# A change to a kernel

A Trainium2 kernel in raw Bass. Each change is traced through the code before it is run; then its result is given, and at the end why.

## The inputs

From the reference program:

~~~python
kernel_name = 'mk_adaln_ffn_d2_seqx_r4_870a35'
~~~

The reference program's inputs, by name, type and shape:

~~~text
x: float32 [4, 512, 512]
fside_BxSxS_0: float32 [4, 512, 512]
cond_512: float32 [4, 128]
L0_cond_w: float32 [512]
L0_cond_u: float32 [512]
L0_ffn_gate_w: float32 [16, 512]
L0_ffn_w1: float32 [16, 352, 512]
L0_ffn_w2: float32 [16, 512, 352]
L0_ffn_w3: float32 [16, 352, 512]
L0_ffn_sw1: float32 [704, 512]
L0_ffn_sw2: float32 [512, 704]
L0_ffn_sw3: float32 [704, 512]
L1_cond_w: float32 [512]
L1_cond_u: float32 [512]
L1_ffn_w1: float32 [2048, 512]
L1_ffn_b1: float32 [2048]
L1_ffn_ln_g: float32 [2048]
L1_ffn_ln_b: float32 [2048]
L1_ffn_w2: float32 [512, 2048]
L1_ffn_b2: float32 [512]
~~~

## The kernel

This version passes the check below. Parts that the changes do not touch are left out, as marked.

~~~python
from contextlib import ExitStack
import concourse.bass as bass
from concourse import mybir
P = 128
F32 = mybir.dt.float32
F32R = mybir.dt.float32r
BF16 = mybir.dt.bfloat16
F16 = mybir.dt.float16
I32 = mybir.dt.int32
ALU = mybir.AluOpType
ACT = mybir.ActivationFunctionType
AX_X = mybir.AxisListType.X
B, T, C = 4, 512, 512
CK = C // P
TT = T // P
NT = B * TT
E, TOPK = 16, 2
F = 352
FT = 3
SF = 704
SFT = 6
INNER = 2048
IK = INNER // P
NBLK = (B * T * TOPK + E * (P - 1)) // P
# ... lines 25 to 33 left out
def ds(i, n=1):
    return bass.ds(i, n)
def f32(ap):
    return ap.bitcast(F32)
def build(nc, xT, kT, x, cond, wu, gate, sw13, sw2, w13, w2, wp, b1, lng, lnb, b2, out,
          xslots, yslots, yshared):
    with ExitStack() as ctx:
        base = nc.sbuf_base
        base += -base % 64
        top = [base]
        def region(nbytes):
            at = top[0]
            top[0] += nbytes + (-nbytes % 32)
            return at
        def at(name, shape, dt, offset):
# ... lines 49 to 54 left out
        def place(offset, tensors):
            got = []
            for name, shape, dt in tensors:
                got.append(at(name, shape, dt, offset))
                offset += size(shape, dt) + (-size(shape, dt) % 64)
            return got, offset
        def keep(name, shape, dt):
            return at(name, shape, dt, region(size(shape, dt)))
# ... lines 63 to 71 left out
        turn_after = keep("turn_after", [1, NBLK + 1], I32)
        turn = keep("turn", [1, NBLK + 1], I32)
# ... lines 74 to 77 left out
        A = region(2 * 4 * (2 * CK * SF + SFT * C))
        Bx = region(2 * 2 * CK * T * 4)
        Ch = region(2 * SFT * T * 4)
# ... lines 81 to 83 left out
        assert top[0] <= nc.sbuf_usable_end, (top[0], nc.sbuf_usable_end)
        ratio = at("ratio", [P, B * CK, T], F32, Bx)
        wq = at("wq", [P, NW, PIECE], BF16, W)
        w1q, w2q = wq[:, 0:NPIECE], wq[:, NPIECE:NW]
        y_sb = at("y_sb", [P, 2, C], F32, Y)
        def wait(eng, sem, value):
            if type(value) is not int or value > 0:
# ... lines 91 to 99 left out
        def wkv(s, bufs, ps_d):
            k_in, x_in, ev, uv, fw, bw, mixed = bufs
# ... lines 102 to 113 left out
            def prep_dve(dve, u):
                p = u % 2
                dve.wait_ge(s[f"k_in{p}"], landed(u))
                dve.tensor_scalar(ev[:, p, 1], k_in[:, p], 30.0, None, ALU.min).then_inc(s["k_clipped"], 1)
                dve.tensor_scalar(uv[:, p, 1], k_in[:, p], wu_sb[:, 1, u % CK:u % CK + 1], 30.0,
                                  ALU.add, ALU.min).then_inc(s["uk_clipped"], 1)
            def prep_exp(act, u):
                p = u % 2
                act.wait_ge(s["k_clipped"], u + 1)
                act.activation(ev[:, p, 1], ev[:, p, 1], ACT.Exp).then_inc(s["ek_ready"], 1)
                act.wait_ge(s["uk_clipped"], u + 1)
                act.activation(uv[:, p, 1], uv[:, p, 1], ACT.Exp).then_inc(s["eu_ready"], 1)
            def prep_x(act, u):
# ... lines 127 to 130 left out
                act.activation(x_in[:, p], x_in[:, p], ACT.Copy, bias=1.0).then_inc(s["ex"], 1)
# ... lines 132 to 134 left out
            def prep_pool(pool, u):
                p = u % 2
                pool.wait_ge(s["ek_ready"], u + 1)
                pool.tensor_tensor(ev[:, p, 0], ev[:, p, 1], k_in[:, p], ALU.mult).then_inc(s["ev_ready"], 1)
                pool.wait_ge(s["eu_ready"], u + 1)
                pool.tensor_tensor(uv[:, p, 0], uv[:, p, 1], k_in[:, p], ALU.mult).then_inc(s["uv_ready"], 1)
            def mix_scans(dve, u):
                p = u % 2
                held = ps_d[:, u:u + 1].to_broadcast([P, T])
                dve.wait_ge(s["ev_ready"], u + 1)
                wait(dve, s["mixed_ready"], u)
                for j in range(2):
                    dve.tensor_tensor_scan(fw[:, j], held, ev[:, p, j], 0.0,
                                           ALU.mult, ALU.add).then_inc(s["step"], 1)
                for j in range(2):
                    dve.tensor_tensor_scan(bw[:, j, ::-1], held, ev[:, p, j, ::-1], 0.0,
                                           ALU.mult, ALU.add).then_inc(s["step"], 1)
            def mix_rest(dve, u):
# ... lines 153 to 156 left out
                dve.scalar_tensor_tensor(out=fw[:, :, 0:T - 1], in0=bw[:, :, 1:T], scalar=d, in1=fw[:, :, 0:T - 1],
# ... lines 158 to 160 left out
                dve.tensor_tensor(fw[:], fw[:], uv[:, p], ALU.add).then_inc(s["step"], 1)
                dve.wait_ge(s["step"], steps * u + 6)
                dve.wait_ge(s["ex"], 2 * u + 2)
                dve.scalar_tensor_tensor(out=fw[:, 1], in0=fw[:, 1], scalar=1e-8, in1=x_in[:, p],
                                         op0=ALU.max, op1=ALU.mult).then_inc(s["step"], 1)
                dve.wait_ge(s["step"], steps * u + 7)
                dve.reciprocal(fw[:, 1], fw[:, 1]).then_inc(s["step"], 1)
# ... lines 168 to 170 left out
                dve.scalar_tensor_tensor(out=mixed[:, p], in0=fw[:, 0], scalar=unit_out[:, b, c:c + 1], in1=fw[:, 1],
# ... lines 172 to 174 left out
        wkv_bufs, _ = place(W, [
            ("k_in", [P, 2, T], F32), ("x_in", [P, 2, T], F32),
            ("ev", [P, 2, 2, T], F32),
            ("uv", [P, 2, 2, T], F32),
            ("fw", [P, 2, T], F32),
            ("bw", [P, 2, T], F32),
            ("mixed", [P, 2, T], F32)])
        held_over = ExitStack()
        ps_d = held_over.enter_context(nc.psum_tensor("ps_d", [P, B * CK], F32))
        load, load_k, prep_dve, prep_exp, prep_x, prep_act, prep_pool, mix_scans, mix_rest = wkv(sm, wkv_bufs, ps_d)
        with ExitStack() as st:
            s = Sems("c")
            (cond_sb, ea, tf, dfac, ofac), _ = place(A, [
# ... lines 188 to 237 left out
        tok = at("tok", [P, NT, C], F32, D)
        with ExitStack() as st:
            s = sm
            mixed = wkv_bufs[-1]
            (s13h, s13l, s2h, s2l), _ = place(A, [
                ("s13h", [P, 2, CK, SF], F32R), ("s13l", [P, 2, CK, SF], F32R),
                ("s2h", [P, SFT, C], F32R), ("s2l", [P, SFT, C], F32R)])
            (xh, xl), _ = place(Bx, [("xh", [P, 2, CK, T], F32R), ("xl", [P, 2, CK, T], F32R)])
            (hh, hl), _ = place(Ch, [("hh", [P, SFT, T], F32R), ("hl", [P, SFT, T], F32R)])
            stage = at("stage", [P, 4, SF], F32, D + 8 * C * 4)
            zero = at("zero", [P, C], F32, D + (NT - 1) * C * 4)
            CLEAR = 5
            raw = at("raw", [P, 2, PIECE], F32, D + 2 * TT * C * 4)
            junk2 = at("junk2", [P, PIECE], BF16, D + 3 * TT * C * 4)
            tables, tend = place(W, [
                ("below", [P, P], BF16), ("ones_b", [P, P], BF16), ("mask", [P, NT, E], BF16),
                ("index16", [P, E], F32), ("full", [P, NT], F32), ("block_no", [1, NBLK + 1], F32),
                ("top", [P, NT], F32), ("cand", [P, NT, E], F32), ("chosen", [P, TOPK, NT, E], F32),
# ... lines 256 to 264 left out
            gate_sb = at("gate_sb", [P, CK, E], F32, top[0])
            hbase = top[0] + CK * E * 4
            hf = at("hf", [P, 2, T], F32, hbase)
            th = at("th", [P, 2, T], F32, W + 36864)
            ps_t = st.enter_context(nc.psum_tensor("ps_t", [P, TT, P], F32))
            ps_l = st.enter_context(nc.psum_tensor("ps_l", [P, 512], F32))
            ps_u = st.enter_context(nc.psum_tensor("ps_u", [P, 2, 2, T], F32))
# ... lines 272 to 276 left out
            for f in range(SFT):
                rows = min(P, SF - f * P)
                pieces.append((sw2[f * P:f * P + rows], s2h[0:rows, f], s2l[0:rows, f], rows, C))
# ... lines 280 to 285 left out
            def _(sp):
                load(sp, 1)
                sp.dma_start(gate_sb[:], gate).then_inc(s["gate_in"], 16)
                for n, (src, _, _, rows, cols) in enumerate(pieces):
                    if n >= 4:
                        sp.wait_ge(s["piece_lo"], n - 3)
                    sp.dma_start(stage[0:rows, n % 4, 0:cols], src).then_inc(s[f"piece_in{n % 4}"], 16)
# ... lines 293 to 319 left out
            def _(pool):
                def x_lo(b, c):
                    u = CK * b + c
                    pool.wait_ge(s["x_hi"], u + 1)
                    pool.tensor_tensor(xl[:, b % 2, c], mixed[:, c % 2], f32(xh[:, b % 2, c]), ALU.subtract).then_inc(s["x_lo"], 1)
                def h_lo(b, f):
# ... lines 326 to 328 left out
                    pool.tensor_tensor(hl[0:r, f], hf[0:r, f % 2], f32(hh[0:r, f]), ALU.subtract).then_inc(s["h_lo"], 1)
# ... lines 330 to 347 left out
                def pieces_lo(c):
                    for n in range(cut[c], cut[c + 1]):
                        _, hi, lo, rows, cols = pieces[n]
                        pool.wait_ge(s["piece_hi"], n + 1)
                        pool.tensor_tensor(lo, stage[0:rows, n % 4, 0:cols], f32(hi), ALU.subtract).then_inc(s["piece_lo"], 1)
# ... lines 353 to 394 left out
            def _(act):
                def x_hi(b, c):
# ... lines 397 to 399 left out
                    act.activation(xh[:, b % 2, c], mixed[:, c % 2], ACT.Copy).then_inc(s["x_hi"], 1)
                def tokens(b, c):
# ... lines 402 to 405 left out
                    act.activation(tok[:, TT * b:TT * (b + 1), c * P:(c + 1) * P], ps_t[:], ACT.Copy).then_inc(s["tok_ready"], 1)
# ... lines 407 to 411 left out
                def h_hi(b, f):
# ... lines 413 to 415 left out
                    wait(act, s["down_done"], TT * b)
                    act.activation(hh[0:r, f], hf[0:r, f % 2], ACT.Copy).then_inc(s["h_hi"], 1)
                def evict(b, t):
                    y = TT * b + t
                    act.wait_ge(s["down_done"], y + 1)
                    wait(act, s[f"y_out{t % 2}"], 16 * (2 * b + t // 2))
                    act.activation(y_sb[:, t % 2], y_bank(b, t), ACT.Copy).then_inc(s["y_evicted"], 1)
# ... lines 423 to 426 left out
                def pieces_hi(c):
                    for n in range(cut[c], cut[c + 1]):
                        _, hi, _, rows, cols = pieces[n]
                        act.wait_ge(s[f"piece_in{n % 4}"], 16 * (n // 4 + 1))
                        act.activation(hi, stage[0:rows, n % 4, 0:cols], ACT.Copy).then_inc(s["piece_hi"], 1)
# ... lines 432 to 509 left out
            def _(dve):
# ... lines 511 to 529 left out
                def choose():
                    step(dve.tensor_reduce(top_[:], probs[:], AX_X, ALU.max))
                    dve.tensor_tensor(probs[:], probs[:], over_experts(top_[:]), ALU.subtract).then_inc(s["centred"], 1)
# ... lines 533 to 547 left out
                def place_rows():
# ... lines 549 to 554 left out
                    step(dve.tensor_tensor(first_[:], ends[:], blocks[:], ALU.subtract))
# ... lines 556 to 578 left out
                    step(dve.tensor_copy(turn[:], changes[:]))
                    step(dve.tensor_scalar(turn_after[:], changes[:], 1.0, None, ALU.add))
# ... lines 581 to 592 left out
                dve.tensor_copy(ps_d[:], decay[:, 0].rearrange("p b c -> p (b c)")).then_inc(s["held"], 1)
                dve.wait_ge(s["held"], 1)
# ... lines 595 to 634 left out
            def _(pe):
                def turn(b, c):
# ... lines 637 to 640 left out
                    for t in range(TT):
                        last = pe.transpose(ps_t[:, t], m[:, t * P:(t + 1) * P], ident[:])
                    last.then_inc(s["turned"], 1)
                    if c == 0:
                        wait(pe, s["logits_read"], b)
                    for t in range(TT):
                        last = pe.matmul(ps_lg[:, t], m[:, t * P:(t + 1) * P], gate_sb[:, c], start=(c == 0 and t == 0),
                                         stop=(c == CK - 1 and t == TT - 1), skip_group_check=True)
                    last.then_inc(s["mixed_read"], 1)
                def up_half(b, f, w):
                    n = SFT * b + f
                    r = rows_of(f)
                    if w == 0:
                        wait(pe, s["hidden"], n - 1)
                    if f == 0 and w == 0:
                        pe.wait_ge(s["x_lo"], CK * (b + 1))
                    for c in range(CK):
                        hi, lo = s13h[:, w, c, f * P:f * P + r], s13l[:, w, c, f * P:f * P + r]
                        for i, (l_, r_) in enumerate(((hi, xh), (hi, xl), (lo, xh))):
                            last = pe.matmul(ps_u[0:r, f % 2, w], l_, r_[:, b % 2, c], start=(c == 0 and i == 0),
                                             stop=(c == CK - 1 and i == 2))
                    if w == 1:
                        last.then_inc(s["up_done"], 1)
                def up(b, f):
                    for w in range(2):
                        up_half(b, f, w)
                def down(b, t):
                    y = TT * b + t
                    wait(pe, s["y_evicted"], y - 1 if b == B - 1 and t else y)
                    for f in range(SFT):
                        if t == 0:
                            pe.wait_ge(s["h_lo"], SFT * b + f + 1)
                        r = rows_of(f)
                        hi, lo = hh[0:r, f, t * P:(t + 1) * P], hl[0:r, f, t * P:(t + 1) * P]
                        for i, (l_, r_) in enumerate(((hi, s2h[0:r, f]), (hi, s2l[0:r, f]), (lo, s2h[0:r, f]))):
                            last = pe.matmul(y_bank(b, t), l_, r_, start=(f == 0 and i == 0),
                                             stop=(f == SFT - 1 and i == 2))
                    last.then_inc(s["down_done"], 1)
                def count():
                    pe.wait_ge(s["tok_ready"], NUNIT)
                    pe.wait_ge(s["logits_read"], B)
                    pe.wait_ge(s["tables"], 2)
                    pe.wait_ge(s["mask"], 1)
                    pe.wait_ge(s["abs_summed"], NW)
                    pe.matmul(ps_l[:, 64:64 + NW], ones[:], abs_sum, start=True, stop=True)
                    pe.matmul(ps_r, below[:], mask[:], start=True, stop=False, skip_group_check=True)
                    for t in range(NT - 1):
                        last = pe.matmul(ps_r[:, t + 1:NT], ones_b[:], mask[:, t].unsqueeze(1).to_broadcast([P, NT - 1 - t, E]),
                                         start=False, stop=t == NT - 2, skip_group_check=True)
                    for t in range(NT):
                        last = pe.matmul(ps_l[:, 0:E], ones_b[:], mask[:, t], start=t == 0, stop=t == NT - 1)
                    last.then_inc(s["ranked"], 1)
                pe.wait_ge(s["gate_in"], 16)
                for c in range(CK):
                    turn(0, c)
                pe.wait_ge(s["piece_lo"], len(pieces))
                for b in range(B):
                    up(b, 0)
                    if b:
                        down(b - 1, 0)
                    if b == B - 1:
                        count()
                    up_half(b, 1, 0)
                    if b:
                        down(b - 1, 1)
                    up_half(b, 1, 1)
                    if b:
                        down(b - 1, 2)
                    if b < B - 1:
                        turn(b + 1, 0)
                    up_half(b, 2, 0)
                    if b:
                        down(b - 1, 3)
                    up_half(b, 2, 1)
                    up(b, 3)
                    if b < B - 1:
                        turn(b + 1, 1)
                    up(b, 4)
                    if b < B - 1:
                        turn(b + 1, 2)
                    up(b, 5)
                    if b < B - 1:
                        turn(b + 1, 3)
                for t in range(TT):
                    down(B - 1, t)
        held_over.close()
        with ExitStack() as st:
            shared_out = [s["y_out0"], s["y_out1"]]
            s = Sems("e")
            NU, ND = CK, FT
# ... lines 731 to 745 stand in the diff
                ("piece0", [P, PIECE], F32)])
# ... lines 747 to 753 stand in the diff
            ps_h = st.enter_context(nc.psum_tensor("ps_h", [P, 4, P], F32))
            ps_1 = st.enter_context(nc.psum_tensor("ps_1", [P, 2, 512], F32))
            ps_3 = st.enter_context(nc.psum_tensor("ps_3", [P, 2, 512], F32))
            ps_o = st.enter_context(nc.psum_tensor("ps_o", [P, C], F32))
            ps_d = st.enter_context(nc.psum_tensor("ps_d1", [P, NUNIT], F32))
            block = st.enter_context(nc.Block())
            decay1 = decay[:, 1].rearrange("p b c -> p (b c)")
            out1 = unit_out[:].rearrange("p b c -> p (b c)")
            u1 = unit_u[:].rearrange("p b c -> p (b c)")
            winv1 = winv[:].rearrange("p l n -> p (l n)")
            assert NW == NUNIT
            k_units = kT.rearrange("b c p t -> (b c) p t")
            assert PER * NUNIT >= NBLK > PER * (NUNIT - 1)
            def rows(j):
                return min(P, F - j * P)
            def every_block(eng, body):
                R = 2 * PER
                held = {}
                for i in range(R):
                    body(i, i % 2, i // PER, i % PER, held, i)
                with eng.Fori(1, NBLK // R) as j:
                    held = {}
                    for i in range(R):
                        body(R * j + i, i % 2, 2 * j + i // PER, i % PER, held, i)
                held = {}
                for i in range(R * (NBLK // R), NBLK):
                    body(i, i % 2, i // PER, i % PER, held, i)
            def is_first(i):
                return type(i) is int and i == 0
# ... lines 783 to 789 stand in the diff
                follows = eng.value_load(more[0:1, ds(i)], min_val=0, max_val=1)
                with eng.If(follows > 0):
                    load_(i, eng.value_load(turns[0:1, ds(i)], min_val=0, max_val=E))
            @block.sync
            def _(sp):
                def expert_at(i):
                    return sp.value_load(next_expert[0:1, ds(i)], min_val=0, max_val=E - 1)
                def up_weights(i, n):
                    e = expert_at(i)
                    for j in range(NU):
                        if n is not None:
                            sp.wait_ge(*lo_count(n, j))
# ... lines 802 to 811 stand in the diff
                    sp.dma_start(rows_in[:, q], xslots[ds(i * P, P)]).then_inc(s[f"rows_in{q}"], 16)
                def k_load(u, p, first):
                    if not first:
                        sp.wait_ge(s["uv_ready"], u - 1)
                    sp.dma_start(k_in[:, p], k_units[ds(u)].rearrange("a p t -> p (a t)")).then_inc(s[f"k_in{p}"], 16)
                def piece_load(m, p, first):
                    if not first:
                        sp.wait_ge(s["ternary"], m - 1)
                    sp.dma_start(piece[p][:], wp[ds(m)].rearrange("a p n -> p (a n)")).then_inc(s[f"w_in{p}"], 16)
                def store(i, p):
                    sp.wait_ge(s["y_evicted"], i + 1)
# ... lines 823 to 829 stand in the diff
                        store(i - 3, 1 - p)
# ... lines 831 to 849 stand in the diff
                sp.wait_ge(s["y_out1"], 16 * (NBLK // 2))
            @block.gpsimd
            def _(pool):
                def split(i, n):
# ... lines 854 to 863 stand in the diff
            @block.scalar
            def _(act):
                def exps(u):
                    act.wait_ge(s["clipped"], 2 * u + 1)
                    act.activation(ev[:, 1], ev[:, 1], ACT.Exp).then_inc(s["exped"], 1)
                    act.wait_ge(s["clipped"], 2 * u + 2)
                    act.activation(uv[:, 1], uv[:, 1], ACT.Exp).then_inc(s["exped"], 1)
                def a_hi(i, p, two_before):
                    act.wait_ge(s["x_turned"], i + 1)
                    if two_before:
                        act.wait_ge(s["up_done"], i)
                    act.activation(ah[:, p], ps_x[:], ACT.Copy).then_inc(s["a_hi"], 1)
                def b_hi(i, p):
                    act.wait_ge(s["h_turned"], i + 1)
                    if type(i) is not int or i >= 2:
                        act.wait_ge(s["down_done"], i)
                    act.activation(bh[:, p], ps_h[:, 0:FT], ACT.Copy).then_inc(s["b_hi"], 1)
                def evict(i, p):
                    act.wait_ge(s["down_done"], i + 2)
                    if type(i) is not int or i >= 2:
                        act.wait_ge(s[f"y_out{p}"], 8 * (i - p))
                    else:
                        act.wait_ge(shared_out[p], 16 * NT // 2)
                    act.activation(y_sb[:, p], ps_o[:], ACT.Copy).then_inc(s["y_evicted"], 1)
                def split_up(n):
# ... lines 889 to 907 stand in the diff
                        act.wait_ge(s["rounded"], u + 1)
                    act.wait_ge(s["up_done"], i + 2)
                    if not is_first(i):
                        act.wait_ge(s["hidden"], i)
                    act.activation(gatev[:], ps_1[:, p, 0:F], ACT.Tanh, scale=0.5).then_inc(s["tanh"], 1)
                    if not is_first(i):
# ... lines 914 to 923 stand in the diff
                            split_up(n)
                    if part == PER - 1:
                        ternary(u, part_parity(p, part))
                        exps(u + 1)
                def ternary(m, p):
                    act.activation(wq[:, ds(m)].rearrange("p a n -> p (a n)"), piece[p][:], ACT.Copy,
                                   bias=-ROUND).then_inc(s["ternary"], 1)
                def part_parity(p, part):
# ... lines 932 to 938 stand in the diff
                evict(NBLK - 2, (NBLK - 2) % 2)
                act.wait_ge(s["rounded"], NW)
                ternary(NW - 1, (NW - 1) % 2)
                evict(NBLK - 1, (NBLK - 1) % 2)
            @block.vector
            def _(dve):
# ... lines 945 to 953 stand in the diff
                                             op0=ALU.add, op1=ALU.mult).then_inc(s["silu"], 1)
                    dve.wait_ge(s["silu"], i + 1)
                    if not is_first(i):
                        dve.wait_ge(s["h_turned"], i)
                    dve.scalar_tensor_tensor(out=hid[:, 0:F], in0=gatev[:], scalar=0.5, in1=ps_3[:, p, 0:F],
                                             op0=ALU.mult, op1=ALU.mult).then_inc(s["hidden"], 1)
                STEPS = 8
                def clip(u, p):
                    if not is_first(u):
                        dve.wait_ge(s["step"], STEPS * (u - 1) + 6)
                    dve.wait_ge(s[f"k_in{p}"], 8 * (u - p) + 16)
                    dve.tensor_scalar(ev[:, 1], k_in[:, p], 30.0, None, ALU.min).then_inc(s["clipped"], 1)
                    dve.tensor_scalar(uv[:, 1], k_in[:, p], u1[:, ds(u)], 30.0, ALU.add, ALU.min).then_inc(s["clipped"], 1)
                def scan(u, to, j, back):
                    d = ps_d[:, ds(u)].to_broadcast([P, T])
                    o, i_ = (to[:, j, ::-1], ev[:, j, ::-1]) if back else (to[:, j], ev[:, j])
                    dve.tensor_tensor_scan(o, d, i_, 0.0, ALU.mult, ALU.add).then_inc(s["step"], 1)
                def finish(u):
                    dve.wait_ge(s["step"], STEPS * u + 8)
                    dve.scalar_tensor_tensor(out=ratio[:, ds(u)].rearrange("p a t -> p (a t)"), in0=fw[:, 0],
                                             scalar=out1[:, ds(u)], in1=fw[:, 1],
                                             op0=ALU.mult, op1=ALU.mult).then_inc(s["ratio"], 1)
                def early(u, p, part):
                    if part == 0:
                        if not is_first(u):
                            finish(u - 1)
                        dve.wait_ge(s["exped"], 2 * u + 1)
                        dve.tensor_tensor(ev[:, 0], ev[:, 1], k_in[:, p], ALU.mult).then_inc(s["ev_ready"], 1)
                    if part == 1:
                        dve.wait_ge(s["step"], STEPS * u + 4)
                        dve.scalar_tensor_tensor(out=fw[:, :, 0:T - 1], in0=bw[:, :, 1:T], scalar=decay1[:, ds(u)],
                                                 in1=fw[:, :, 0:T - 1], op0=ALU.mult, op1=ALU.add).then_inc(s["step"], 1)
                        dve.wait_ge(s[f"w_in{p}"], 8 * (u - p) + 16)
                        dve.tensor_scalar(piece[p][:], piece[p][:], winv1[:, ds(u)], -1.0, ALU.mult, ALU.max).then_inc(s["scaled"], 1)
                    if part == 2:
                        dve.wait_ge(s["scaled"], u + 1)
                        dve.tensor_scalar(piece[p][:], piece[p][:], 1.0, ROUND, ALU.min, ALU.add).then_inc(s["rounded"], 1)
                        if type(u) is not int or u < NUNIT - 1:
                            clip(u + 1, 1 - p)
                def late(u, p, part):
                    if part == 0:
                        if not is_first(u):
                            dve.wait_ge(s["ratio"], u)
                        dve.wait_ge(s["ev_ready"], u + 1)
                        for to, back in ((fw, False), (bw, True)):
                            for j in range(2):
                                scan(u, to, j, back)
                    if part == 1:
                        dve.wait_ge(s["exped"], 2 * u + 2)
                        dve.tensor_tensor(uv[:, 0], uv[:, 1], k_in[:, p], ALU.mult).then_inc(s["uv_ready"], 1)
                        dve.wait_ge(s["uv_ready"], u + 1)
                        dve.wait_ge(s["step"], STEPS * u + 5)
                        dve.tensor_tensor(fw[:], fw[:], uv[:], ALU.add).then_inc(s["step"], 1)
                        dve.wait_ge(s["step"], STEPS * u + 6)
                        dve.tensor_scalar(fw[:, 1], fw[:, 1], 1e-8, None, ALU.max).then_inc(s["step"], 1)
                    if part == 2:
                        dve.wait_ge(s["step"], STEPS * u + 7)
                        dve.reciprocal(fw[:, 1], fw[:, 1]).then_inc(s["step"], 1)
                def body(i, p, u, part, held, at):
                    pu = (p - part) % 2
                    if not is_last(i):
# ... lines 1015 to 1022 stand in the diff
                a_lo(0, 0)
                dve.tensor_copy(ps_d[:], decay1).then_inc(s["held"], 1)
# ... lines 1025 to 1031 stand in the diff
            @block.tensor
            def _(pe):
                def turn_x(i, q, nth):
                    pe.wait_ge(s[f"rows_in{q}"], 16 * nth + 16)
                    if not is_first(i):
                        pe.wait_ge(s["a_lo"], i)
                    for c in range(CK):
                        last = pe.transpose(ps_x[:, c], rows_in[:, q, c * P:(c + 1) * P], ident[:])
                    last.then_inc(s["x_turned"], 1)
# ... lines 1041 to 1047 stand in the diff
                def up(i, p, n):
                    pe.wait_ge(s["a_lo"], i + 1)
                    for c in range(CK):
                        pe.wait_ge(*lo_count(n, c))
                        for w, ps in enumerate((ps_1, ps_3)):
                            hi, lo = (buffer(v, n, c)[:, w * F:(w + 1) * F] for v in (wuh, wul))
                            for k, (l_, r_) in enumerate(((ah, hi), (ah, lo), (al, hi))):
                                last = pe.matmul(ps[:, p, 0:F], l_[:, p, c], r_, start=(c == 0 and k == 0),
# ... lines 1056 to 1071 stand in the diff
                def body(i, p, u, part, held, at):
                    if not is_last(i):
                        turn_x(i + 1, (part + 1) % PER, u + (part + 1) // PER)
                    held[at] = turn_of(i)
                    up(i, p, held[at])
                    if not is_first(i):
                        turn_h(i - 1)
                    if type(i) is not int or i >= 2:
                        if at - 2 not in held:
                            held[at - 2] = turn_of(i - 2)
                        down(i - 2, p, held[at - 2])
                pe.wait_ge(s["up_done"], 1)
                turn_x(0, 0, 0)
                every_block(pe, body)
                down(NBLK - 2, (NBLK - 2) % 2, turn_of(NBLK - 2))
                turn_h(NBLK - 1)
                down(NBLK - 1, (NBLK - 1) % 2, turn_of(NBLK - 1))
        with ExitStack() as st:
            s = Sems("f")
            RING, LEAD = 4, 5
            groups = [(t, t + 2) for t in range(0, NT, 2)]
            group_of = {t: g for g, v in enumerate(groups) for t in range(*v)}
            STATS = 6
            (x1, hid5, pre, lng_sb, hq), end = place(A, [
                ("x1", [P, NT, C], F32), ("hid5", [P, 2, INNER], F32), ("pre", [P, INNER], F32),
                ("lng_sb", [P, INNER], F32), ("hq", [P, INNER], F16)])
            assert end <= Bx
            (lnb_sb, ya, yb, z1, brow, hqT, junk, sig), end = place(Ch, [
                ("lnb_sb", [P, INNER], F32), ("ya", [P, RING, C], F32), ("yb", [P, RING, C], F32),
                ("z1", [P, RING, C], F32), ("brow", [BR, INNER], F32R), ("hqT", [P, IK, P], BF16),
                ("junk", [P, 2, INNER], BF16), ("sig", [P, 2, C], F32)])
            assert end <= W
            (out_sb, xqT, xq, ident_h, wh, half), end = place(W + 32768, [
                ("out_sb", [P, 2, C], F32), ("xqT", [P, 2, CK, P], BF16), ("xq", [P, C], F16),
                ("ident_h", [P, P], F16), ("wh", [P, 1], F32), ("half", [P, NT], F32)])
            assert end <= Y
            (acols, arow, junk1), end = place(Y, [
                ("acols", [P, RING, BR], F32R), ("arow", [BR, 2, P], F32R), ("junk1", [P, C], BF16)])
            assert end <= top[0]
            names = ("ssq", "ms1", "rstd1", "amax1", "m1", "quant1", "halfalpha", "ia", "gsum", "negmu", "vsum", "msv",
                     "rstd", "amax2", "m2", "quant2", "hsum", "ms2", "r2", "beta")
            stats_, end = place(top[0], [(n, [P, NT], F32) for n in names])
            assert end <= nc.sbuf_usable_end
            (ssq, ms1, rstd1, amax1, m1, quant1, halfalpha, ia, gsum, negmu, vsum, msv,
             rstd, amax2, m2, quant2, hsum, ms2, r2, beta) = stats_
            braw = at("braw", [BR, INNER], F32, A + 4 * (NT * C + 2 * INNER))
            ps_i = st.enter_context(nc.psum_tensor("ps_i", [P, INNER], F32))
            ps_k = st.enter_context(nc.psum_tensor("ps_k", [P, IK // 2, P], F16))
            ps_z = st.enter_context(nc.psum_tensor("ps_z", [P, C], F32))
            ps_r = st.enter_context(nc.psum_tensor("ps_rt", [P, CK, P], F32))
            ps_m = st.enter_context(nc.psum_tensor("ps_m", [P, 512], F32))
            ps_a = ps_m[:, 0:P]
            ps_q = ps_m[:, 2 * P:4 * P].bitcast(F16).rearrange("p (c n) -> p c n", c=CK)
            block = st.enter_context(nc.Block())
            FIRST, LAST = -LEAD - 2, NT + 1
            def there(t):
                return 0 <= t < NT
            def nth(t):
                return t // RING + 1
            def col(v, t):
                return v[:, t:t + 1]
            def steps(step):
                for t in range(FIRST, LAST + 1):
                    step(t)
            @block.sync
            def _(sp):
                def base(t):
                    if t >= RING:
                        sp.wait_ge(s["summed"], 2 * (t - RING + 1))
                    sp.dma_start(x1[:, t], yshared[t]).then_inc(s[f"base_in{t % RING}"], 16)
                def store(t):
                    sp.wait_ge(s["out_ready"], t + 1)
                    sp.dma_start(out[t], out_sb[:, t % 2]).then_inc(s[f"out{t % 2}"], 16)
                for t in range(RING):
                    base(t)
                sp.dma_start(lng_sb[:], lng.to_broadcast([P, INNER])).then_inc(s["rows_in"], 16)
                sp.dma_start(lnb_sb[:], lnb.to_broadcast([P, INNER])).then_inc(s["rows_in"], 16)
                sp.wait_ge(s["filled"], 1)
                for r in (0, 32, 64):
                    sp.dma_start(braw[r:r + 1], b1).then_inc(s["b_in"], 16)
# ... lines 1152 to 1159 left out
            def _(pool):
                def gather(t):
                    p = t % RING
                    wait(pool, s["summed"], 2 * (t - RING + 1))
                    for k, dst in enumerate((ya, yb)):
# ... lines 1165 to 1197 left out
            def _(act):
                def turned_half(t, h):
                    act.wait_ge(s["h_turned"], 2 * t + h + 1)
                    wait(act, s["down_done"], t)
                    n = IK // 2
                    act.activation(hqT[:, h * n:(h + 1) * n], ps_k[:], ACT.Copy, bias=-ROUND16).then_inc(s["hqT"], 1)
                def step(t):
                    if t == FIRST + 1:
                        act.wait_ge(s["b_in"], 48)
                        act.activation(brow[:], braw[:], ACT.Copy, scale=0.5).then_inc(s["brow"], 1)
# ... lines 1208 to 1213 left out
                    if there(t - 1):
# ... lines 1215 to 1217 left out
                        act.activation(col(ms2, t - 1), col(hsum, t - 1), ACT.Copy, bias=EPS, scale=1.0 / INNER).then_inc(s["sq"], 1)
                    if there(t):
# ... lines 1220 to 1222 left out
                        act.activation(col(negmu, t), col(gsum, t), ACT.Copy, scale=-1.0 / INNER).then_inc(s["mid"], 1)
# ... lines 1224 to 1226 left out
                        act.activation(col(msv, t), col(vsum, t), ACT.Copy, bias=EPS, scale=1.0 / INNER).then_inc(s["mid"], 1)
# ... lines 1228 to 1230 left out
                    if there(g):
# ... lines 1232 to 1234 left out
                        if g % 2:
                            v = slice(*groups[group_of[g]])
                            act.wait_ge(s["sq1"], g + 1)
                            act.activation(ms1[:, v], ssq[:, v], ACT.Copy, bias=EPS, scale=1.0 / C).then_inc(s["ms1"], 1)
                    if there(t + 2):
                        act.wait_ge(s["stat"], STATS * group_of[t + 2] + 2)
                        wait(act, s["x_turned"], t + 2)
                        act.activation(xq[:], z1[:, (t + 2) % RING], ACT.Copy, bias=ROUND16, scale=col(quant1, t + 2)).then_inc(s["xq"], 1)
# ... lines 1243 to 1248 left out
                    if there(t + 2):
                        act.wait_ge(s["x_turned"], t + 3)
                        wait(act, s["up_done"], t + 1)
                        act.activation(xqT[:, t % 2], ps_q, ACT.Copy, bias=-ROUND16).then_inc(s["xqT"], 1)
                        act.activation(arow[:, t % 2], ps_a, ACT.Copy).then_inc(s["xqT"], 1)
                steps(step)
            @block.vector
            def _(dve):
                def combine(t):
                    p = t % RING
                    dve.wait_ge(s[f"gathered{p}"], 48 * nth(t))
                    for k, rows_ in enumerate((ya, yb)):
# ... lines 1261 to 1273 left out
                def stats(g):
# ... lines 1275 to 1293 left out
                    dve.tensor_tensor(f32(acols[:, q, 32]), ia[:, v], f32(acols[:, q, 0]), ALU.subtract).then_inc(s["stat"], 1)
                def step(t):
# ... lines 1296 to 1298 left out
                    if t == FIRST + 2:
                        dve.wait_ge(s["brow"], 1)
                        dve.scalar_tensor_tensor(out=brow[64:65], in0=braw[64:65], scalar=0.5, in1=f32(brow[64:65]),
                                                 op0=ALU.mult, op1=ALU.subtract).then_inc(s["brow_lo"], 1)
# ... lines 1303 to 1310 left out
                    if there(t - 2):
                        o = t - 2
                        dve.wait_ge(s["down_done"], o + 1)
# ... lines 1314 to 1318 left out
                    if there(t):
                        if t == 0:
                            dve.wait_ge(s["rows_in"], 32)
# ... lines 1322 to 1349 left out
            def _(pe):
                def up(t):
# ... lines 1352 to 1360 left out
                    for n in range(INNER // C):
                        last = pe.matmul(ps_i[:, n * C:(n + 1) * C], arow[:, t % 2], brow[:, n * C:(n + 1) * C],
                                         start=False, stop=True)
                    last.then_inc(s["up_done"], 1)
                def turn_half(t, h):
                    n = IK // 2
                    for k in range(n):
                        last = pe.transpose(ps_k[:, k], hq[:, (h * n + k) * P:(h * n + k + 1) * P], ident_h[:])
                    last.then_inc(s["h_turned"], 1)
                def step(t):
# ... lines 1371 to 1379 left out
                    if there(t + LEAD):
                        wait(pe, s["z1"], 2 * (t + LEAD) - 1)
                        for c in range(CK):
                            u, m = CK * ((t + LEAD) // TT) + c, (t + LEAD) % TT
                            last = pe.transpose(ps_r[:, c], ratio[:, u, m * P:(m + 1) * P], ident[:])
                        last.then_inc(s["ratio_turned"], 1)
# ... lines 1386 to 1394 left out
                    if there(t - 1):
                        pe.wait_ge(s["hqT"], 2 * t)
                        wait(pe, s["out_ready"], t - 1)
                        for k in range(IK):
                            last = pe.matmul(ps_z[:], hqT[:, k], w2q[:, k // 2, (k % 2) * C:(k % 2 + 1) * C],
                                             start=k == 0, stop=k == IK - 1)
                        last.then_inc(s["down_done"], 1)
                steps(step)
def laid_out(inputs):
# ... lines 1404 to 1412 left out
    arrays = {
# ... lines 1414 to 1422 left out
        "w2": a("L0_ffn_w2").swapaxes(1, 2),
# ... lines 1424 to 1445 left out
~~~

## The check

Each version is built for the chip and then run in the instruction-level simulator with its race detector on. The run must end, and the outputs must be finite and agree with the reference within bounds. A version can fail by a data race, a semaphore race, a deadlock, NaN or inf, wrong values, a read of memory that it has not written, or a refusal by the build. The simulator fills memory that was never written with NaN and refuses most reads of bytes that still belong to an earlier tile.

## Change 1, to the kernel above

~~~diff
--- before.py
+++ after.py
@@ -731,15 +731,15 @@
             NG = NU + ND
             NROWS = 3
             PER = 3
-            (wuh, wul, wdh, wdl), end = place(A, [
+            (wuh, wul, wd), end = place(A, [
                 ("wuh", [P, 2, CK, 2 * F], F32R), ("wul", [P, 2, CK, 2 * F], F32R),
-                ("wdh", [P, 2, FT, C], F32R), ("wdl", [P, 2, FT, C], F32R)])
+                ("wd", [P, 2, FT, C], F32)])
             assert end <= Bx
-            (rawu, rawd, rows_in, hid, ah, al, bh, ev, uv, fw, bw, piece0), end = place(Ch, [
-                ("rawu", [P, CK, 2 * F], F32), ("rawd", [P, FT, C], F32), ("rows_in", [P, NROWS, C], F32),
+            (rawu, rows_in, hid, ah, al, bh, ev, uv, fw, bw, piece0), end = place(Ch, [
+                ("rawu", [P, CK, 2 * F], F32), ("rows_in", [P, NROWS, C], F32),
                 ("hid", [P, FT * P], F32),
                 ("ah", [P, 2, CK, P], F32R), ("al", [P, 2, CK, P], F32R),
-                ("bh", [P, 2, FT, P], F32R),
+                ("bh", [P, 2, FT, P], F32),
                 ("ev1", [P, 2, T], F32),
                 ("uv1", [P, 2, T], F32),
                 ("fw1", [P, 2, T], F32), ("bw1", [P, 2, T], F32),
@@ -747,7 +747,7 @@
             assert end <= W, (end, W)
             (k_in, piece1), end = place(W + 32768, [("k_in1", [P, 2, T], F32), ("piece1", [P, PIECE], F32)])
             piece = (piece0, piece1)
-            (bl, gatev), end2 = place(top[0], [("bl", [P, 2, FT, P], F32R), ("gatev", [P, F], F32)])
+            (gatev,), end2 = place(top[0], [("gatev", [P, F], F32)])
             assert end2 <= nc.sbuf_usable_end
             assert end <= Y
             ps_x = st.enter_context(nc.psum_tensor("ps_x", [P, CK, P], F32))
@@ -783,7 +783,7 @@
             def is_last(i):
                 return type(i) is int and i == NBLK - 1
             def lo_count(n, j):
-                return s["pool_lo"], NG * n + j + 1
+                return s["pool_lo"], NU * n + j + 1
             def buffer(t, n, j):
                 return t[:, ds(n % 2), j].rearrange("p a n -> p (a n)")
             def when_more(eng, i, turns, load_):
@@ -802,10 +802,10 @@
                         sp.dma_start(rawu[:, j], w13[ds(e), j].rearrange("a p n -> p (a n)")).then_inc(s[f"wu_in{j}"], 16)
                 def down_weights(i, n):
                     e = expert_at(i)
+                    if type(n) is not int:
+                        sp.wait_ge(s["down_done"], i + 2)
                     for j in range(ND):
-                        if n is not None:
-                            sp.wait_ge(s["pool_lo"], NG * n + NU + j + 1)
-                        sp.dma_start(rawd[0:rows(j), j], w2[ds(e), j * P:j * P + rows(j)].rearrange("a p n -> p (a n)")).then_inc(s[f"wd_in{j}"], 16)
+                        sp.dma_start(buffer(wd, n, j)[0:rows(j)], w2[ds(e), j * P:j * P + rows(j)].rearrange("a p n -> p (a n)")).then_inc(s[f"wd_in{j}"], 16)
                 def rows_load(i, q, first):
                     if not first:
                         sp.wait_ge(s["x_turned"], i - NROWS + 1)
@@ -823,7 +823,6 @@
                     sp.dma_start(yslots[ds(i * P, P)], y_sb[:, p]).then_inc(s[f"y_out{p}"], 16)
                 def body(i, p, u, part, held, at):
                     ahead = not (type(i) is int and i >= NBLK - 2)
-                    here = not (type(i) is int and i >= NBLK - 1)
                     if not (type(i) is int and i >= NBLK - NROWS):
                         rows_load(i + NROWS, part, False)
                     if not (type(i) is int and i < 3):
@@ -831,19 +830,20 @@
                     if part == 0 and (type(u) is not int or 1 <= u < NUNIT - 1):
                         k_load(u + 1, (p + 1) % 2, False)
                         piece_load(u + 1, (p + 1) % 2, False)
-                    if here:
-                        when_more(sp, i, turn, down_weights)
+                    if type(i) is not int or i >= 2:
+                        when_more(sp, i - 2, turn_after, down_weights)
                     if ahead:
                         when_more(sp, i + 1, turn, up_weights)
                 for q in range(NROWS):
                     rows_load(q, q, True)
                 up_weights(NBLK, None)
-                down_weights(NBLK, None)
+                down_weights(NBLK, 0)
                 for p in range(2):
                     k_load(p, p, True)
                     piece_load(p, p, True)
                 when_more(sp, 0, turn, up_weights)
                 every_block(sp, body)
+                when_more(sp, NBLK - 2, turn_after, down_weights)
                 for i in range(NBLK - 3, NBLK):
                     store(i, i % 2)
                 sp.wait_ge(s["y_out0"], 16 * ((NBLK + 1) // 2))
@@ -854,10 +854,6 @@
                     for j in range(NU):
                         pool.wait_ge(s["wu_hi"], NU * n + j + 1)
                         pool.tensor_tensor(buffer(wul, n, j), rawu[:, j], f32(buffer(wuh, n, j)), ALU.subtract).then_inc(s["pool_lo"], 1)
-                    for j in range(ND):
-                        r = rows(j)
-                        pool.wait_ge(s["wd_hi"], ND * n + j + 1)
-                        pool.tensor_tensor(buffer(wdl, n, j)[0:r], rawd[0:r, j], f32(buffer(wdh, n, j)[0:r]), ALU.subtract).then_inc(s["pool_lo"], 1)
                 split(0, 0)
                 with pool.Fori(0, NBLK - 1) as i:
                     when_more(pool, i, turn_after, split)
@@ -889,19 +885,12 @@
                     for j in range(NU):
                         act.wait_ge(s[f"wu_in{j}"], 16 * (n + 1))
                         act.activation(buffer(wuh, n, j), rawu[:, j], ACT.Copy).then_inc(s["wu_hi"], 1)
-                def split_down(n):
-                    for j in range(ND):
-                        r = rows(j)
-                        act.wait_ge(s[f"wd_in{j}"], 16 * (n + 1))
-                        act.activation(buffer(wdh, n, j)[0:r], rawd[0:r, j], ACT.Copy).then_inc(s["wd_hi"], 1)
                 def looked_up(i):
                     return (act.value_load(more[0:1, ds(i)], min_val=0, max_val=1),
                             act.value_load(turn_after[0:1, ds(i)], min_val=0, max_val=E))
                 def body(i, p, u, part, held, at):
                     if not is_last(i):
                         held[at] = looked_up(i)
-                    if not is_first(i) and at - 1 not in held:
-                        held[at - 1] = looked_up(i - 1)
                     if not is_last(i):
                         a_hi(i + 1, 1 - p, not is_first(i))
                     if part == PER - 1:
@@ -914,10 +903,6 @@
                         b_hi(i - 1, 1 - p)
                     if type(i) is not int or i >= 2:
                         evict(i - 2, p)
-                    if not is_first(i):
-                        follows, n = held[at - 1]
-                        with act.If(follows > 0):
-                            split_down(n)
                     if not is_last(i):
                         follows, n = held[at]
                         with act.If(follows > 0):
@@ -932,7 +917,6 @@
                     return (p - part) % 2
                 a_hi(0, 0, False)
                 split_up(0)
-                split_down(0)
                 exps(0)
                 every_block(act, body)
                 b_hi(NBLK - 1, (NBLK - 1) % 2)
@@ -945,9 +929,6 @@
                 def a_lo(i, p):
                     dve.wait_ge(s["a_hi"], i + 1)
                     dve.tensor_tensor(al[:, p], ps_x[:], f32(ah[:, p]), ALU.subtract).then_inc(s["a_lo"], 1)
-                def b_lo(i, p):
-                    dve.wait_ge(s["b_hi"], i + 1)
-                    dve.tensor_tensor(bl[:, p], ps_h[:, 0:FT], f32(bh[:, p]), ALU.subtract).then_inc(s["b_lo"], 1)
                 def hidden(i, p):
                     dve.wait_ge(s["tanh"], i + 1)
                     dve.scalar_tensor_tensor(out=gatev[:], in0=gatev[:], scalar=1.0, in1=ps_1[:, p, 0:F],
@@ -1015,8 +996,6 @@
                         a_lo(i + 1, 1 - p)
                     early(u, pu, part)
                     hidden(i, p)
-                    if not is_first(i):
-                        b_lo(i - 1, 1 - p)
                     late(u, pu, part)
                 dve.memset(hid[:, F:FT * P], 0.0).then_inc(s["up_done"], 1)
                 dve.memset(hid[:, 0:F], 0.0).then_inc(s["down_done"], 1)
@@ -1025,7 +1004,6 @@
                 clip(0, 0)
                 dve.wait_ge(s["held"], 1)
                 every_block(dve, body)
-                b_lo(NBLK - 1, (NBLK - 1) % 2)
                 early(NUNIT - 1, (NUNIT - 1) % 2, PER - 1)
                 late(NUNIT - 1, (NUNIT - 1) % 2, PER - 1)
                 finish(NUNIT - 1)
@@ -1041,7 +1019,7 @@
                 def turn_h(i):
                     pe.wait_ge(s["hidden"], i + 1)
                     if not is_first(i):
-                        pe.wait_ge(s["b_lo"], i)
+                        pe.wait_ge(s["b_hi"], i)
                     for f in range(FT):
                         last = pe.transpose(ps_h[:, f], hid[:, f * P:(f + 1) * P], ident[:])
                     last.then_inc(s["h_turned"], 1)
@@ -1056,16 +1034,13 @@
                                                  stop=(c == CK - 1 and k == 2))
                     last.then_inc(s["up_done"], 1)
                 def down(i, p, n):
-                    pe.wait_ge(s["b_lo"], i + 1)
-                    pe.wait_ge(s["pool_lo"], NG * n + NG)
+                    pe.wait_ge(s["b_hi"], i + 1)
                     if not is_first(i):
                         pe.wait_ge(s["y_evicted"], i)
                     for f in range(FT):
                         r = rows(f)
-                        hi, lo = (buffer(v, n, f)[0:r] for v in (wdh, wdl))
-                        for k, (l_, r_) in enumerate(((bh, hi), (bh, lo), (bl, hi))):
-                            last = pe.matmul(ps_o[:], l_[0:r, p, f], r_, start=(f == 0 and k == 0),
-                                             stop=(f == FT - 1 and k == 2))
+                        pe.wait_ge(s[f"wd_in{f}"], 16 * (n + 1))
+                        last = pe.matmul(ps_o[:], bh[0:r, p, f], buffer(wd, n, f)[0:r], start=f == 0, stop=f == FT - 1)
                     last.then_inc(s["down_done"], 1)
                 def turn_of(i):
                     return pe.value_load(turn[0:1, ds(i)], min_val=0, max_val=E - 1)
~~~

### Trace

1. The hunks in order, without judgement.
- Region A: `wdh`, `wdl` (F32R) become one `wd` [P,2,FT,C] F32. Ch: `rawd` goes; `bh` becomes F32; later tiles move down 6144 bytes.
- top[0]: `bl` goes and `gatev` moves to the start.
- `lo_count` uses NU instead of NG.
- SP: `down_weights` writes `wd` by DMA, guarded by `down_done`, and is called with `i - 2` and `turn_after`, plus once after the loop.
- Pool and ACT: the down split goes, with `wd_hi`.
- DVE: `b_lo` goes. PE: `turn_h` and `down` wait on `b_hi`; `down` waits on `wd_in{f}` and runs one F32 product per f.

2. Region A layout: `wuh` takes 2*4*704*4 = 22528 bytes, `wul` the same, `wd` 2*3*512*4 = 12288, total 57344 against 69632 before. `wd` starts at A+45056, exactly over the earlier `s2h`. Can its first DMA hit PE reads of `s2h` by `down(B - 1, 3)`? The same question arises for `rawu` at Ch, where `hh` is read by those same matmuls, and `up_weights(NBLK, None)` carries no wait in the passing kernel. Both have the same last reader, so the block boundary that orders `rawu` after `hh` orders `wd` after `s2h`. The writers of `s2h` and `s2l` finished before PE passed `pe.wait_ge(s["piece_lo"], len(pieces))`. Closed on that boundary.

3. Ch after the shift: `rawu` 0..11264, `rows_in` ..17408, `hid` ..18944, `ah` ..23040, `al` ..27136, `bh` ..30208, `ev` ..34304, `uv` ..38400, `fw` ..42496, `bw` ..46592, then `piece0`. The whole shrinks, so the asserts hold. The newly early writers are the DMAs into `rows_in` (still over `hh`/`hl`) and `piece0` (probably over `tok`, the lines that set D being left out). DMA readers of `tok` would have to fill `xslots`, which `rows_load(q, q, True)` reads without a wait, so those had ended. Engine accesses there are behind the same boundary. `gatev` at top[0] lies over `gate_sb`, whose PE reads belong to the former block.

4. `lo_count`: Pool now increments `pool_lo` NU = 4 times per split. For turn 0 pieces 0..3 give 1..4; for turn 1, 5..8. `NU * n + j + 1` gives those numbers. Its users, PE `up` and SP `up_weights`, follow the same function. No `wd_hi` or `b_lo` wait survives in printed lines.

5. Which load belongs to which turn? `more[i]` with `turn_after[i]` drives ACT `split_up(n)` and Pool `split`, so n is the turn after block i's own. `expert_at(i)` reads `next_expert[i]`, as the old call did for block i. NBLK = (4096 + 2032)//128 = 47. Body i from 2 to 46 treats i-2 = 0..44, and the call after the loop treats 45. Pool's loop runs 0..45. Every change of expert is covered once, and turn 0 comes from `down_weights(NBLK, 0)`.

6. Is a slot overwritten while read? Turn n goes to slot n%2, last read by turn n-2. The load after block k waits `down_done` >= k+2. DVE's memset gives 1 and `down(0)` gives 2, so k+2 means block k's down has completed, and block k is the first of turn n-1. Turn n-2 is therefore finished. For k = 0: wait 2; k = 20: 22; k = 45: 47. A loaded register makes `type(n) is not int` true even when i is static, and the initial load with n = 0 skips the wait properly.

7. Could `wd_in{f}` be met by another load's increments? The Trainium skill's DMA page warns that two DMAs in flight on one semaphore can meet a wait wrongly. Load n+1 is issued only after the first down of turn n, which passed `pe.wait_ge(s[f"wd_in{f}"], 16 * (n + 1))` for f = 0, 1, 2. Thus each semaphore stands at 16*(n+1) in full before its next DMA. The three j have separate semaphores. Closed.

8. Does the new SP wait form a cycle? SP body i waits for `down(i - 2)`, which is in PE body i. That PE body needs rows i+1, loaded in SP body i-2; up weights of block i, loaded at latest in SP body i-2 and split in ACT body i-1; and down weights of block i-2, loaded in SP body i-1 after `down(i - 3)`. `y_evicted` >= i-2 needs `evict(i - 3)`, which needs `store(i - 5)` in SP body i-2. All precede SP body i.
Middle trip i = 20: SP waits 20, PE is in body 20, its weights came from SP body 19 waiting 19. Early trip i = 2: wait 2, `down(0)` uses turn 0, loaded ahead of the loop.

9. Other SP work delayed by that wait: `k_load(u + 1)` stands in SP body 3u and feeds `clip(u + 1)` in DVE body 3u+2. `up_weights(i + 1)` feeds ACT body i+1. `store(i - 3)` precedes the wait. None is needed by PE body i.
Tail: SP's last load waits 47, met by `down(45)`, which follows PE's loop and needs `evict(44)` (ACT body 46, after `store(42)` in SP body 45). Then `turn_h(46)`, `b_hi(46)`, `evict(45)` (needing `store(43)`, SP body 46) and `down(46)` follow. No cycle.

10. `ps_h` and `bh`: `turn_h(i)` waits `b_hi` >= i, so ACT's read of block i-1 has ended, and ACT is now the only reader. `b_hi(i)` overwrites `bh[:, p]` after `down_done` >= i, that is after `down(i - 2)`. `down(i)` waits `b_hi` >= i+1. The bank and both slots stay ordered.

11. Did DVE lean on `b_lo`'s wait elsewhere? `hidden` waits `tanh`, `silu` and `h_turned`; the scans wait `ev_ready` and `ratio`; `clip` waits `step`. For `ps_1` reuse, PE's `turn_h(i)` waits `hidden` before `up(i + 2)`. In ACT, `held[at]` is set in the same body that uses it, so dropping `held[at - 1]` leaves no missing key.

12. Operands: `bh[0:r, p, f]` is [r,128] F32 and `buffer(wd, n, f)[0:r]` is [r,512] F32, r = 128, 128, 96. Both sides are F32; F32 products already run on PE with `gate_sb`. 512 F32 columns fill one bank, within the skill's limit. start at f = 0 and stop at f = 2 frame one group in `ps_o`. Rows 96..127 of piece 2 are neither written nor read.
The DMA's destination has a register slot and its source a register expert; partitions remain in dim 0, and n%2 stays within 2 slots. The Trainium skill does not say that such a pair is refused, which leaves a small build risk. Values: one full F32 product replaces three F32R products of split parts, so accuracy has no printed reason to fall.

13. Weighing: no fault was found in counts, slots or order. The riskiest access is the DMA into `wd[:, n % 2]` beside PE's reads, closed by `sp.wait_ge(s["down_done"], i + 2)` and the `wd_in` wait in `down`. What remains is the doubly dynamic DMA and the unprinted region lines. The forecast is a pass.

Verdict before the run: it passes the check (chance of passing: 85 in 100).

### Result

The version passed the check. It also gave the right result on a Trainium2 chip.

## Why change 1 passed

A near version failed with a semaphore race:

~~~text
SemaphoreRace: PE (I-13174) waits for semaphore $166 e_wd_in0 >= 32, which can be met by SP (I-3066) (incremented it to 32) and also by SP (I-3200) (incremented it to 48): on hardware the wait may pass after either.
~~~

From that version to this one:

~~~diff
--- before.py
+++ after.py
@@ -803,4 +803,6 @@
                 def down_weights(i, n):
                     e = expert_at(i)
+                    if type(n) is not int:
+                        sp.wait_ge(s["down_done"], i + 2)
                     for j in range(ND):
                         sp.dma_start(buffer(wd, n, j)[0:rows(j)], w2[ds(e), j * P:j * P + rows(j)].rearrange("a p n -> p (a n)")).then_inc(s[f"wd_in{j}"], 16)
@@ -829,7 +831,6 @@
                         k_load(u + 1, (p + 1) % 2, False)
                         piece_load(u + 1, (p + 1) % 2, False)
-                    if not is_first(i):
-                        sp.wait_ge(s["down_done"], i)
-                        when_more(sp, i - 1, turn_after, down_weights)
+                    if type(i) is not int or i >= 2:
+                        when_more(sp, i - 2, turn_after, down_weights)
                     if ahead:
                         when_more(sp, i + 1, turn, up_weights)
@@ -843,4 +844,5 @@
                 when_more(sp, 0, turn, up_weights)
                 every_block(sp, body)
+                when_more(sp, NBLK - 2, turn_after, down_weights)
                 for i in range(NBLK - 3, NBLK):
                     store(i, i % 2)
~~~

The weak place is reuse of `wd_in{f}` by successive loads, because `down` compares it with `16 * (n + 1)`. Turn 0 needs 16, turn 1 needs 32, and the load of turn 2 ends at 48.

In the near version, SP body i waited `down_done` >= i and then loaded for the turn after that of block i - 1. DVE's memset gives the first count, so i covers only `down(i - 2)`. The first `down` of the old turn, block i - 1, could still be at its wait. That is the message: PE waits `e_wd_in0 >= 32`, which SP can meet at 32 and also at 48. The two loads are likely turns 1 and 2, by those counts.

The wait there already kept the slot safe: turn n-2's last read was over. Only the semaphore was exposed.

Now body i handles `i - 2`, and `sp.wait_ge(s["down_done"], i + 2)` inside `down_weights` makes `down` of that block complete. PE has then passed the `wd_in{f}` waits of the old turn's first `down` before the next increment. The call with `NBLK - 2` after the loop covers the last possible change.

The rule comes from the message, and the Trainium skill's DMA page states its chip side: with two DMAs in flight on one semaphore, early completions of the later can fill the count.

The trace in hindsight. The forecast was right. Step 7 decided it: it asked whether another load's increments could meet the `wd_in{f}` wait, the near version's very fault, and closed it by the completed first `down` of the old turn. Steps 6, 8 and 9 recount correctly: waits 2, 22 and 47 for blocks 0, 20 and 45, with no cycle.

Steps 2 and 3 rested on the block boundary ordering the former block's accesses, and step 3 also on unprinted lines for D and for the filling of `xslots`. The result shows that no race was met there. It also settles step 12's doubt: the build accepts the DMA with a register slot and a register expert, and the single F32 product is accurate enough. The chip run, reported separately, gave the right result.

To carry over. When a DMA load moves straight into a double-buffered operand, check that, before the next load is issued, either every wait on its completion semaphore for the previous load has been passed or the increments which those waits count have all been made; a free slot alone does not show that.
